# A change to a kernel

A Trainium2 kernel in Tile for eight cores. Each change is traced through the code before it is run; then its result is given, and at the end why.

## The inputs

From the reference program:

~~~python
kernel_name = 'mk_adaln_d1_jaxref_r4_60af2d'
~~~

The reference program's inputs, by name, type and shape, before any split over the cores:

~~~text
L0_attn_x: bfloat16 [4, 2048, 256]
L0_attn_Wq: bfloat16 [256, 256]
L0_attn_Wk: bfloat16 [256, 256]
L0_attn_Wv: bfloat16 [256, 256]
L0_attn_Wo: bfloat16 [256, 256]
L0_attn_bo: bfloat16 [256]
L0_attn_proj: bfloat16 [16, 64, 16]
L0_ffn_router_prob: bfloat16 [4, 512, 4]
L0_ffn_norm_w: bfloat16 [256]
L0_ffn_norm_b: bfloat16 [256]
L0_ffn_q_w: bfloat16 [256, 256]
L0_ffn_q_b: bfloat16 [256]
L0_ffn_k_w: bfloat16 [256, 256]
L0_ffn_k_b: bfloat16 [256]
L0_ffn_v_w: bfloat16 [256, 256]
L0_ffn_v_b: bfloat16 [256]
L0_ffn_o_w: bfloat16 [256, 256]
L0_ffn_o_b: bfloat16 [256]
L0_c: bfloat16 [4, 256]
L0_wmod: bfloat16 [256, 1536]
~~~

## The kernel

This version passes the check below.

~~~python
import numpy as np
import ml_dtypes
import concourse.bass as bass
from concourse import mybir
from concourse.libnrt import (
    TRN2_NUM_CORES_PER_NODE,
    PhysicalAddress,
    get_dma_mask_from_physical,
    logical_to_physical_core_id,
)
BF = mybir.dt.bfloat16
F32 = mybir.dt.float32
ALU = mybir.AluOpType
ACTF = mybir.ActivationFunctionType
AX = mybir.AxisListType
ET = mybir.EngineType
GAMMA = 0.7
EPS_F = 1e-6
EPS_LN = 1e-5
QBLOCKS = [(0, 512), (512, 256), (768, 256)]
def input_shard_spec():
    return {
        "L0_attn_x": (("core_a", "core_b"), "hbm", None),
        "L0_c": (("core_a", "core_b"), None),
    }
def _const_bf16():
    ident = np.eye(128, dtype=np.float32)
    ind = np.zeros((128, 1024), np.float32)
    for h in range(16):
        ind[h, h * 64:(h + 1) * 64] = -1.0
        ind[16 + h, h * 64:(h + 1) * 64] = -1.0
    ind8 = np.zeros((128, 8), np.float32)
    for h in range(8):
        ind8[h * 16:(h + 1) * 16, h] = 0.5
    m2 = np.zeros((128, 34), np.float32)
    m2[0:64, 0:16] = 1.0
    m2[64:128, 16:32] = 1.0
    m2[0:64, 32] = 1.0
    m2[64:128, 33] = 1.0
    return np.concatenate([ident, ind, ind8, m2], axis=1).astype(ml_dtypes.bfloat16)
def _const_f32():
    p = np.arange(128)
    out = np.zeros((8, 128, 15 + 512), np.float32)
    within = np.where(p < 32, p, np.where((p >= 64) & (p < 96), p - 32, 10000))
    main = (within < 64)
    for r in range(8):
        for seg in range(2):
            m = 256 >> (2 * (r % 2) + seg)
            for c in range(2):
                out[r, :, seg * 2 + c] = (c * 128 + p) < m
            for pair in range(4):
                out[r, :, 4 + seg * 4 + pair] = (pair * 64 + within) < m
            out[r, :, 15 + seg * 256:15 + (seg + 1) * 256] = (np.arange(256) < m)[None, :]
        out[r, :, 12] = main
        out[r, :, 13] = np.where(main, -3.0e38, 0.0)
        out[r, :, 14] = np.where(main, GAMMA, -2.0 * GAMMA)
    return out
def _phys(rank_logical, node_id_4):
    return logical_to_physical_core_id(rank_logical, node_id_4, trn_type="TRN2")
def _engines(src, dst, count):
    free = get_dma_mask_from_physical(src, dst)
    mine = [e for e in range(16) if free >> e & 1][:count]
    return sum(1 << e for e in mine), len(mine)
def kernel(tc, ins, outs):
    nc = tc.nc
    out = outs[0]
    node = TRN2_NUM_CORES_PER_NODE
    cb_t = nc.inline_tensor(_const_bf16(), name="cst_b")
    cf_t = nc.inline_tensor(_const_f32(), name="cst_f")
    IN = {k.replace("L0_", ""): v for k, v in ins.items()}
    NB = len(QBLOCKS)
    with (
        tc.sbuf_pool(name="sb", bufs=1) as sb,
        tc.sbuf_pool(name="wk", bufs=2) as wk,
        tc.psum_pool(name="ps", bufs=2) as ps,
    ):
        KVloc = sb.tile([128, 8, 33], F32, name="KVloc")
        KVrem = sb.tile([128, 8, 33], F32, name="KVrem")
        KL = [sb.tile([128, 4, 512], BF, name=f"KL{g}") for g in range(2)]
        KR = [sb.tile([128, 4, 512], BF, name=f"KR{g}") for g in range(2)]
        VL = [sb.tile([128, 4, 8, 64], BF, name=f"VL{g}") for g in range(2)]
        VR = [sb.tile([128, 4, 8, 64], BF, name=f"VR{g}") for g in range(2)]
        OUTS = [sb.tile([128, n // 128, 256], BF, name=f"OUT{j}") for j, (_, n) in enumerate(QBLOCKS)]
        OREC = [nc.dram_tensor(f"orec{j}", [8, n // 128, 128, 256], BF) for j, (_, n) in enumerate(QBLOCKS)]
        coll = tc.collective(
            replica_groups=[list(range(8))],
            shared_outs=[KVrem[:]] + [t[:] for t in KR + VR + OREC],
            sems=3 + NB,
        )
        with coll as cc:
            s_kv, s_g0, s_g1 = cc.sems[:3]
            s_out = cc.sems[3:]
            def big(name="big"):
                return ps.tile([128, 1024], F32, tag="big", name=name)
            def mm(name="mm"):
                return ps.tile([128, 512], F32, tag="mm", name=name)
            def mmb(name="mmb"):
                return ps.tile([128, 512], BF, tag="mm", name=name)
            def acc(name="acc"):
                return ps.tile([128, 512], F32, tag="acc", name=name)
            nc.scalar.preload_act_table_set("natural_log_exp_and_others")
            X = sb.tile([128, 8, 256], BF, name="X")
            xv = IN["attn_x"][0].rearrange("(t p) d -> p t d", p=128)
            CBI = sb.tile([128, 128], BF, name="CBI")
            CB = sb.tile([128, 1066], BF, name="CB")
            CF = sb.tile([128, 527], F32, name="CF")
            WN = {}
            def load_w(eng, key):
                t = sb.tile([128, 2, 256], BF, name="wn_" + key)
                eng.dma_start(out=t[:], in_=IN[key].rearrange("(c p) d -> p c d", p=128))
                WN[key] = t
            nc.sync.dma_start(out=X[:, 0:4, :], in_=xv[:, 0:4, :])
            cT = sb.tile([128, 2], BF, name="cT")
            nc.scalar.dma_start(out=cT[:], in_=IN["c"][0].rearrange("(k p) -> p k", p=128))
            nc.scalar.dma_start(out=X[:, 4:8, :], in_=xv[:, 4:8, :])
            nc.sync.dma_start(out=CBI[:], in_=cb_t[:, 0:128])
            load_w(nc.sync, "attn_Wk")
            WM = sb.tile([128, 2, 1536], BF, name="WM")
            wmv = IN["wmod"].rearrange("(k p) n -> p k n", p=128)
            PJ = sb.tile([128, 8, 16], BF, name="PJ")
            nc.scalar.dma_start(
                out=PJ[:],
                in_=IN["attn_proj"].rearrange("h m d -> (h m) d").rearrange("(j p) d -> p j d", p=128),
            )
            nc.sync.dma_start(out=WM[:, :, 0:512], in_=wmv[:, :, 0:512])
            nc.sync.dma_start(out=CB[:], in_=cb_t[:, 128:1194])
            load_w(nc.sync, "attn_Wv")
            load_w(nc.sync, "attn_Wq")
            nc.sync.dma_start(out=WM[:, :, 512:1536], in_=wmv[:, :, 512:1536])
            load_w(nc.sync, "attn_Wo")
            pid = nc.sync.partition_id()
            nc.sync.dma_start(out=CF[:], in_=cf_t[bass.ds(pid, 1), :, :].rearrange("o p f -> (o p) f"))
            BO = sb.tile([128, 256], BF, name="BO")
            OB = sb.tile([128, 256], BF, name="OB")
            nc.sync.dma_start(out=BO[:], in_=IN["attn_bo"][:].unsqueeze(0).to_broadcast([128, 256]))
            NWC = sb.tile([128, 2], BF, name="NWC")
            NBC = sb.tile([128, 2], BF, name="NBC")
            nc.sync.dma_start(out=NWC[:], in_=IN["ffn_norm_w"].rearrange("(k p) -> p k", p=128))
            nc.sync.dma_start(out=NBC[:], in_=IN["ffn_norm_b"].rearrange("(k p) -> p k", p=128))
            for key in ("ffn_k_w", "ffn_q_w", "ffn_v_w", "ffn_o_w"):
                load_w(nc.sync, key)
            nc.sync.dma_start(out=OB[:], in_=IN["ffn_o_b"][:].unsqueeze(0).to_broadcast([128, 256]))
            QBb = sb.tile([128, 4], BF, name="QBb")
            VBb = sb.tile([128, 4], BF, name="VBb")
            nc.gpsimd.memset(VBb[:], 0.0)
            qbv = IN["ffn_q_b"].rearrange("(r a d) -> a d r", a=2, d=32)
            vbv = IN["ffn_v_b"].rearrange("(r a d) -> a d r", a=2, d=32)
            for a in range(2):
                for du in range(2):
                    nc.sync.dma_start(out=QBb[a * 64 + du * 32:a * 64 + du * 32 + 32, :], in_=qbv[a])
                nc.sync.dma_start(out=VBb[a * 64:a * 64 + 32, :], in_=vbv[a])
            ident = CBI[:]
            IND = CB[:, 0:1024]
            IND8 = CB[:, 1024:1032]
            M2 = CB[:, 1032:1066]
            qlim = CF[:, 13:14]
            coef = CF[:, 14:15]
            PJN = sb.tile([128, 2, 4, 128], BF, name="PJN")
            nc.vector.memset(PJN[:], 0.0)
            epsT = sb.tile([128, 1], F32, name="epsT")
            nc.vector.memset(epsT[:], EPS_LN)
            ones_b = sb.tile([128, 128], BF, name="ones_b")
            nc.gpsimd.memset(ones_b[:], 1.0)
            ST = {}
            for nm in ("K", "Q"):
                ST[nm] = sb.tile([128, 1024], BF, name="ST" + nm)
                nc.vector.memset(ST[nm][:], 0.0)
            V1 = sb.tile([128, 8, 8, 33], BF, name="V1")
            nc.gpsimd.memset(V1[:, :, :, 32:33], 1.0)
            PJv = PJ[:].rearrange("p (c j) d -> p c j d", c=2)
            for j in range(4):
                for a in range(2):
                    nc.gpsimd.tensor_copy(
                        out=PJN[a * 64:a * 64 + 64, :, j, (2 * j + a) * 16:(2 * j + a) * 16 + 16],
                        in_=PJv[a * 64:a * 64 + 64, :, j, :],
                    )
            e0 = sb.tile([128, 2], F32, name="e0")
            sil = sb.tile([128, 2], BF, name="sil")
            nc.scalar.activation(e0[:], cT[:], ACTF.Exp, scale=-1.0)
            nc.vector.tensor_scalar(e0[:], e0[:], 1.0, None, ALU.add)
            nc.vector.reciprocal(e0[:], e0[:])
            nc.vector.tensor_tensor(sil[:], cT[:], e0[:], ALU.mult)
            WT = {}
            def wtrans(key):
                tp = mmb("tr_w")
                for ic in range(2):
                    for oc in range(2):
                        nc.tensor.transpose(
                            tp[:, ic * 256 + oc * 128:ic * 256 + (oc + 1) * 128],
                            WN[key][:, oc, ic * 128:(ic + 1) * 128], ident,
                        )
                return tp
            def wplain(key):
                tp = wtrans(key)
                t = sb.tile([128, 2, 256], BF, name="wt_" + key)
                nc.scalar.copy(t[:].rearrange("p a b -> p (a b)"), tp[:])
                WT[key] = t
            st6 = sb.tile([128, 8, 6], F32, name="st6")
            mv = sb.tile([128, 8, 2], F32, name="mv")
            rs = sb.tile([128, 8], F32, name="rs")
            xh = sb.tile([128, 8, 256], BF, name="xh", tag="xh")
            hT = [sb.tile([128, 1024], BF, name=f"hT{c}") for c in range(2)]
            def rstd(dst, var):
                nc.scalar.activation(dst, var, ACTF.Ln, bias=epsT[:])
                nc.scalar.activation(dst, dst, ACTF.Exp, scale=-0.5)
            MC = sb.tile([128, 4], F32, name="MC")
            def mod_cols():
                mc = mm("modc")
                for i in range(4):
                    for k in range(2):
                        nc.tensor.matmul(
                            mc[:, i:i + 1], WM[:, k, i * 128:(i + 1) * 128], sil[:, k:k + 1],
                            start=(k == 0), stop=(k == 1),
                        )
                nc.vector.tensor_copy(out=MC[:, 0:2], in_=mc[:, 0:2])
                nc.vector.tensor_scalar(MC[:, 2:4], mc[:, 2:4], 1.0, None, ALU.add)
            def ln1(g):
                for t in range(4 * g, 4 * g + 4):
                    nc.vector.bn_stats(st6[:, t, :], X[:, t, :])
                    nc.vector.bn_aggr(mv[:, t, :], st6[:, t, :])
                rstd(rs[:, 4 * g:4 * g + 4], mv[:, 4 * g:4 * g + 4, 1])
                for t in range(4 * g, 4 * g + 4):
                    nc.vector.tensor_scalar(
                        xh[:, t, :], X[:, t, :], mv[:, t, 0:1], rs[:, t:t + 1], ALU.subtract, ALU.mult
                    )
                if g == 0:
                    mod_cols()
                for c in range(2):
                    tp = mmb("tr_h")
                    for i in range(4):
                        nc.tensor.transpose(
                            tp[:, i * 128:(i + 1) * 128], xh[:, 4 * g + i, c * 128:(c + 1) * 128], ident
                        )
                    nc.scalar.activation(
                        hT[c][:, g * 512:(g + 1) * 512], tp[:], ACTF.Identity,
                        bias=MC[:, c:c + 1], scale=MC[:, 2 + c:3 + c],
                    )
            wplain("attn_Wk")
            ln1(0)
            ln1(1)
            PD = [sb.tile([128, 512], BF, name=f"PD{c}") for c in range(2)]
            for c in range(2):
                tp = mmb("tr_p")
                for j in range(4):
                    nc.tensor.transpose(tp[:, j * 128:(j + 1) * 128], PJN[:, c, j, :], ident)
                nc.scalar.copy(PD[c][:], tp[:])
            MX = {n: sb.tile([128, 8, 16], F32, name="MX" + n) for n in "KQ"}
            FT = {n: [sb.tile([128, 1024], BF, name=f"FT{n}{c}") for c in range(2)] for n in "KQ"}
            SQ = {n: [sb.tile([128, 1024], BF, name=f"SQ{n}{c}", tag=f"SQ{c}") for c in range(2)] for n in "KQ"}
            NN = {n: sb.tile([128, 8, 16], F32, name="NN" + n) for n in "KQ"}
            def proj_T(n, g):
                w = WT["attn_W" + n.lower()]
                sl = slice(g * 512, (g + 1) * 512)
                for c in range(2):
                    p = acc("pT") if n == "K" else mm("pT")
                    for ic in range(2):
                        nc.tensor.matmul(
                            p[:], w[:, ic, c * 128:(c + 1) * 128], hT[ic][:, sl],
                            start=(ic == 0), stop=(ic == 1),
                        )
                    nc.scalar.activation(FT[n][c][:, sl], p[:], ACTF.Copy, scale=0.25)
                    if n == "K":
                        nc.gpsimd.tensor_tensor(SQ[n][c][:, sl], FT[n][c][:, sl], FT[n][c][:, sl], ALU.mult)
                    else:
                        nc.scalar.activation(SQ[n][c][:, sl], p[:], ACTF.Square, scale=0.25)
                nn = mm("nn")
                for i in range(4):
                    t = 4 * g + i
                    for c in range(2):
                        nc.tensor.matmul(
                            nn[:, i * 16 + c * 8:i * 16 + c * 8 + 8],
                            SQ[n][c][:, t * 128:(t + 1) * 128], IND8, start=True, stop=True,
                        )
                nc.scalar.copy(NN[n][:, 4 * g:4 * g + 4, :], nn[:, 0:64].rearrange("p (t h) -> p t h", h=16))
            def pass1(n, t):
                b = big("xw1")
                for c in range(2):
                    nc.tensor.matmul(
                        b[:, c * 512:(c + 1) * 512], FT[n][c][:, t * 128:(t + 1) * 128], PD[c][:],
                        start=True, stop=True,
                    )
                nc.vector.tensor_reduce(
                    MX[n][:, t, :], b[:].rearrange("p (h m) -> p h m", m=64), AX.X, ALU.max
                )
            def shift(n, g):
                sh = wk.tile([128, 4, 16], F32, name="sh")
                shb = wk.tile([128, 4, 32], BF, name="shb")
                nc.gpsimd.tensor_tensor(
                    sh[:], MX[n][:, 4 * g:4 * g + 4, :], NN[n][:, 4 * g:4 * g + 4, :], ALU.add
                )
                nc.gpsimd.tensor_copy(out=shb[:, :, 0:16], in_=sh[:])
                nc.gpsimd.tensor_tensor(shb[:, :, 16:32], sh[:], shb[:, :, 0:16], ALU.subtract)
                tp = mmb("tr_s")
                for i in range(4):
                    nc.tensor.transpose(tp[0:32, i * 128:(i + 1) * 128], shb[:, i, :], ident)
                nc.scalar.copy(ST[n][0:32, g * 512:(g + 1) * 512], tp[0:32, :])
            def vproj(t2):
                p = mm("vp")
                for u in range(2):
                    t = 2 * t2 + u
                    for ic in range(2):
                        nc.tensor.matmul(
                            p[:, u * 256:(u + 1) * 256], hT[ic][:, t * 128:(t + 1) * 128], WT["attn_Wv"][:, ic, :],
                            start=(ic == 0), stop=(ic == 1),
                        )
                nc.scalar.copy(
                    V1[:, 2 * t2:2 * t2 + 2, :, 0:32], p[:].rearrange("p (t r d) -> p t r d", t=2, d=32)
                )
            def pass2K(t):
                b = big("xw2")
                for c in range(2):
                    nc.tensor.matmul(
                        b[:, c * 512:(c + 1) * 512], FT["K"][c][:, t * 128:(t + 1) * 128], PD[c][:],
                        start=True, stop=False,
                    )
                    nc.tensor.matmul(
                        b[:, c * 512:(c + 1) * 512], ST["K"][:, t * 128:(t + 1) * 128],
                        IND[:, c * 512:(c + 1) * 512], start=False, stop=True,
                    )
                ek = wk.tile([128, 1024], BF, name="ek")
                nc.scalar.activation(ek[:], b[:], ACTF.Exp)
                for p in range(8):
                    nc.tensor.matmul(
                        kvacc[:, p * 33:p * 33 + 33], ek[:, p * 128:(p + 1) * 128], V1[:, t, p, :],
                        start=(t == 0 and p == 0), stop=(t == 7 and p == 7), skip_group_check=True,
                    )
            silb = sb.tile([128, 2, 128], BF, name="silb")
            for k in range(2):
                nc.vector.tensor_copy(out=silb[:, k, :], in_=sil[:, k:k + 1].to_broadcast([128, 128]))
            MR = sb.tile([128, 4, 256], F32, name="MR")
            for s in range(2):
                mr = mm("modr")
                for k in range(2):
                    nc.tensor.matmul(
                        mr[:], silb[:, k, :], WM[:, k, 512 + s * 512:1024 + s * 512],
                        start=(k == 0), stop=(k == 1),
                    )
                nc.scalar.copy(MR[:, 2 * s:2 * s + 2, :].rearrange("p a b -> p (a b)"), mr[:])
            SBr = MR[:, 1, :]
            CB1 = sb.tile([128, 256], F32, name="CB1")
            nc.vector.tensor_scalar(CB1[:], MR[:, 2, :], 1.0, None, ALU.add)
            def clamp(i, name, eng):
                dst = sb.tile([128, 256], F32, name=name)
                sg = wk.tile([128, 256], F32, name="sg", bufs=1)
                ab = wk.tile([128, 256], F32, name="ab", bufs=1)
                eng.tensor_scalar(sg[:], MR[:, i, :], 0.0, 2.0, ALU.is_ge, ALU.mult)
                eng.tensor_scalar(sg[:], sg[:], -1.0, None, ALU.add)
                eng.tensor_tensor(ab[:], sg[:], MR[:, i, :], ALU.mult)
                eng.tensor_scalar(ab[:], ab[:], 0.25, None, ALU.max)
                eng.tensor_tensor(dst[:], sg[:], ab[:], ALU.mult)
                return dst
            GA = clamp(0, "GA", nc.vector)
            BOG = sb.tile([128, 256], F32, name="BOG")
            nc.gpsimd.tensor_tensor(BOG[:], BO[:], GA[:], ALU.mult)
            X1 = sb.tile([128, 8, 256], F32, name="X1")
            for t in range(8):
                nc.gpsimd.tensor_tensor(X1[:, t, :], X[:, t, :], BOG[:], ALU.add)
            proj_T("K", 0)
            for t in range(4):
                pass1("K", t)
            shift("K", 0)
            proj_T("K", 1)
            for t in range(4, 8):
                pass1("K", t)
            shift("K", 1)
            wplain("attn_Wv")
            wplain("attn_Wq")
            vproj(0)
            vproj(1)
            WOG = sb.tile([128, 2, 256], BF, name="WOG")
            tp = wtrans("attn_Wo")
            for ic in range(2):
                nc.vector.tensor_tensor(WOG[:, ic, :], tp[:, ic * 256:(ic + 1) * 256], GA[:], ALU.mult)
            NWM = sb.tile([128, 4], F32, name="NWM")
            NBM = sb.tile([128, 4], F32, name="NBM")
            nwf = sb.tile([128, 2], F32, name="nwf")
            nc.vector.tensor_copy(out=nwf[:], in_=NWC[:])
            for s in range(2):
                nc.vector.tensor_tensor(NWM[:, 2 * s:2 * s + 2], NWC[:], CF[:, 2 * s:2 * s + 2], ALU.mult)
                nc.vector.tensor_tensor(NBM[:, 2 * s:2 * s + 2], NBC[:], CF[:, 2 * s:2 * s + 2], ALU.mult)
            QB = sb.tile([128, 4], F32, name="QB")
            nc.vector.tensor_copy(out=QB[:], in_=QBb[:])
            WD = {}
            for key in ("ffn_k_w", "ffn_q_w"):
                tp = wtrans(key)
                t = sb.tile([128, 2, 512], BF, name="wd_" + key)
                tv = t[:].rearrange("p c (a u d) -> p (c a) u d", u=2, d=32)
                src = tp[:].rearrange("p (a d) -> p a d", d=32)
                nc.scalar.copy(tv[:, :, 0, :], src)
                nc.vector.tensor_copy(out=tv[:, :, 1, :], in_=src)
                WD[key] = t
            wplain("ffn_v_w")
            KW2 = sb.tile([128, 2, 512], BF, name="KW2", tag="kw2")
            for ic in range(2):
                nc.scalar.activation(
                    KW2[:, ic, :], WD["ffn_k_w"][:, ic, :], ACTF.Square, scale=nwf[:, ic:ic + 1]
                )
            sgp = mm("sig")
            for p in range(4):
                for ic in range(2):
                    nc.tensor.matmul(
                        sgp[:, p:p + 1], KW2[:, ic, p * 128:(p + 1) * 128], ones_b[:, 0:1],
                        start=(ic == 0), stop=(ic == 1),
                    )
            KBI = sb.tile([128, 4], F32, name="KBI")
            nc.vector.tensor_scalar(KBI[:], sgp[:, 0:4], 1e-30, None, ALU.add)
            nc.scalar.activation(KBI[:], KBI[:], ACTF.Ln)
            nc.scalar.activation(KBI[:], KBI[:], ACTF.Exp, scale=0.5)
            nc.vector.tensor_scalar(KBI[:], KBI[:], coef, None, ALU.mult)
            nc.vector.memset(WD["ffn_k_w"][:].rearrange("p c (a u d) -> p (c a) u d", u=2, d=32)[:, :, 1, :], 0.0)
            proj_T("Q", 0)
            kvacc = acc("kvacc")
            for t in range(4):
                pass2K(t)
                pass1("Q", t)
            shift("Q", 0)
            vproj(2)
            vproj(3)
            proj_T("Q", 1)
            for t in range(4, 8):
                pass2K(t)
                pass1("Q", t)
            shift("Q", 1)
            vs = acc("vs")
            for t in range(8):
                nc.tensor.matmul(
                    vs[:, 0:264], ones_b[:], V1[:, t, :, :].rearrange("p a b -> p (a b)"),
                    start=(t == 0), stop=(t == 7),
                )
            kvf = KVloc[:].rearrange("p a b -> p (a b)")
            nc.vector.tensor_scalar(kvf, vs[:, 0:264], EPS_F, None, ALU.mult)
            nc.vector.tensor_tensor(kvf, kvf, kvacc[:, 0:264], ALU.add)
            NE = 16
            def pair_send(transfers, sem):
                for arm in tc.SwitchCoreId([ET.Pool], n=4 * node):
                    lg = arm.logical
                    base = lg - lg % 8
                    me = arm.pa.phys
                    dst = _phys(base + ((lg % 8) ^ 1), arm.node_id_4)
                    mask, cnt = _engines(me, dst, NE)
                    assert cnt == NE, cnt
                    pa = PhysicalAddress.from_phys(dst)
                    for o, i in transfers:
                        cc.remote_dma(o, i, remote_sem=sem, pid=pa.pnc, routing_id=pa.rid, dma_engine_mask=mask)
            pair_send([(KVrem[:], KVloc[:])], s_kv)
            cc.wait_inc(s_kv, NE, acquire=[KVrem[:]])
            EQ = sb.tile([128, 8, 1024], BF, name="EQ")
            def pass2Q(g):
                sl = slice(g * 512, (g + 1) * 512)
                for p2 in range(4):
                    b = big("xwq")
                    for i in range(2):
                        p = 2 * p2 + i
                        c = p // 4
                        nc.tensor.matmul(
                            b[:, i * 512:(i + 1) * 512], PD[c][:, (p % 4) * 128:(p % 4 + 1) * 128],
                            FT["Q"][c][:, sl], start=True, stop=False,
                        )
                        nc.tensor.matmul(
                            b[:, i * 512:(i + 1) * 512], IND[:, p * 128:(p + 1) * 128],
                            ST["Q"][:, sl], start=False, stop=True,
                        )
                    nc.scalar.activation(
                        EQ[:, 2 * p2:2 * p2 + 2, sl], b[:].rearrange("p (a b) -> p a b", a=2), ACTF.Exp
                    )
            for g in range(2):
                nc.gpsimd.memset(VL[g][:, :, :, 32:64], 1.0)
            pass2Q(0)
            pass2Q(1)
            KVB = sb.tile([128, 8, 34], BF, name="KVB")
            KVE = sb.tile([128, 8, 34], BF, name="KVE")
            nc.vector.tensor_tensor(KVloc[:], KVloc[:], KVrem[:], ALU.add)
            nc.vector.tensor_tensor(
                KVB[:, :, 0:32], KVloc[:, :, 0:32], M2[:, 0:32].unsqueeze(1).to_broadcast([128, 8, 32]), ALU.mult
            )
            nc.vector.tensor_tensor(
                KVB[:, :, 32:34], KVloc[:, :, 32:33].to_broadcast([128, 8, 2]),
                M2[:, 32:34].unsqueeze(1).to_broadcast([128, 8, 2]), ALU.mult,
            )
            nc.vector.tensor_scalar(
                KVE[:].rearrange("p a b -> p (a b)"), KVB[:].rearrange("p a b -> p (a b)"), EPS_F, None, ALU.mult
            )
            H2 = sb.tile([128, 8, 256], F32, name="H2")
            Y2 = sb.tile([128, 8, 256], BF, name="Y2", tag="xh")
            sa1 = sb.tile([128, 8, 6], F32, name="sa1")
            ma1 = sb.tile([128, 8, 2], F32, name="ma1")
            ra1 = sb.tile([128, 8], F32, name="ra1")
            sa2 = sb.tile([128, 8, 6], F32, name="sa2")
            ma2 = sb.tile([128, 8, 2], F32, name="ma2")
            ra2 = sb.tile([128, 8], F32, name="ra2")
            XN = [[sb.tile([128, 512], BF, name=f"XN{g}{c}") for c in range(2)] for g in range(2)]
            QA = [sb.tile([128, 4, 512], BF, name=f"QA{g}") for g in range(2)]
            def attn1(t):
                a = acc("nd") if t < 4 else mm("nd")
                for p in range(8):
                    nc.tensor.matmul(
                        a[:, p * 34:(p + 1) * 34], EQ[:, p, t * 128:(t + 1) * 128], KVB[:, p, :],
                        start=(p == 0), stop=False, skip_group_check=True,
                    )
                nc.tensor.matmul(
                    a[:, 0:272], ones_b[:], KVE[:].rearrange("p a b -> p (a b)"),
                    start=False, stop=True, skip_group_check=True,
                )
                av = a[:, 0:272].rearrange("p (r f) -> p r f", f=34)
                dn = wk.tile([128, 8, 2], F32, name="dn")
                nc.vector.tensor_scalar(dn[:], av[:, :, 32:34], 64.0 * EPS_F, None, ALU.add)
                nc.vector.reciprocal(dn[:], dn[:])
                at = wk.tile([128, 256], BF, name="at")
                nc.vector.tensor_tensor(
                    at[:].rearrange("p (r a d) -> p r a d", a=2, d=16),
                    av[:, :, 0:32].rearrange("p r (a d) -> p r a d", a=2),
                    dn[:].unsqueeze(3).to_broadcast([128, 8, 2, 16]), ALU.mult,
                )
                tp = mmb("tr_a")
                for c in range(2):
                    nc.tensor.transpose(tp[:, c * 128:(c + 1) * 128], at[:, c * 128:(c + 1) * 128], ident)
                aT = wk.tile([128, 256], BF, name="aT")
                nc.scalar.copy(aT[:], tp[:, 0:256])
                wo = mm("wo")
                for c in range(2):
                    nc.tensor.matmul(
                        wo[:, 0:256], aT[:, c * 128:(c + 1) * 128], WOG[:, c, :], start=(c == 0), stop=(c == 1)
                    )
                nc.vector.tensor_tensor(X1[:, t, :], wo[:, 0:256], X1[:, t, :], ALU.add)
                nc.vector.bn_stats(sa1[:, t, :], X1[:, t, :])
                nc.vector.bn_aggr(ma1[:, t, :], sa1[:, t, :])
                rstd(ra1[:, t:t + 1], ma1[:, t, 1:2])
                nc.vector.scalar_tensor_tensor(
                    H2[:, t, :], X1[:, t, :], ma1[:, t, 0:1], CB1[:], ALU.subtract, ALU.mult
                )
                nc.vector.scalar_tensor_tensor(
                    H2[:, t, :], H2[:, t, :], ra1[:, t:t + 1], SBr, ALU.mult, ALU.add
                )
                nc.vector.bn_stats(sa2[:, t, :], H2[:, t, :])
                nc.vector.bn_aggr(ma2[:, t, :], sa2[:, t, :])
                rstd(ra2[:, t:t + 1], ma2[:, t, 1:2])
                nc.vector.tensor_scalar(
                    Y2[:, t, :], H2[:, t, :], ma2[:, t, 0:1], ra2[:, t:t + 1], ALU.subtract, ALU.mult
                )
            def qkv(g):
                for c in range(2):
                    tp = mmb("tr_y")
                    for i in range(4):
                        nc.tensor.transpose(
                            tp[:, i * 128:(i + 1) * 128], Y2[:, 4 * g + i, c * 128:(c + 1) * 128], ident
                        )
                    if g == 0 and c == 0:
                        nc.scalar.activation(
                            XN[g][c][:], tp[:], ACTF.Identity,
                            bias=NBM[:, 2 * g + c:2 * g + c + 1], scale=NWM[:, 2 * g + c:2 * g + c + 1],
                        )
                    else:
                        nc.vector.tensor_scalar(
                            XN[g][c][:], tp[:], NWM[:, 2 * g + c:2 * g + c + 1],
                            NBM[:, 2 * g + c:2 * g + c + 1], ALU.mult, ALU.add,
                        )
                def kq(p):
                    if g == 0:
                        b = big("qk")
                        m = [b[:, 0:512], b[:, 512:1024]]
                    else:
                        m = [mm("qk1")[:], mm("qk2")[:]]
                    for i, key in enumerate(("ffn_k_w", "ffn_q_w")):
                        for ic in range(2):
                            nc.tensor.matmul(
                                m[i], WD[key][:, ic, p * 128:(p + 1) * 128], XN[g][ic][:],
                                start=(ic == 0), stop=(ic == 1),
                            )
                    if g == 0:
                        nc.scalar.activation(KL[g][:, p, :], m[0], ACTF.Identity, bias=KBI[:, p:p + 1])
                    else:
                        nc.vector.tensor_scalar(KL[g][:, p, :], m[0], KBI[:, p:p + 1], None, ALU.add)
                    nc.vector.tensor_scalar(QA[g][:, p, :], m[1], QB[:, p:p + 1], qlim, ALU.add, ALU.max)
                def vv(i):
                    m = mm("v2")
                    for ic in range(2):
                        nc.tensor.matmul(
                            m[:, 0:256], XN[g][ic][:, i * 128:(i + 1) * 128], WT["ffn_v_w"][:, ic, :],
                            start=(ic == 0), stop=(ic == 1),
                        )
                    src = m[:, 0:256].rearrange("p (h d) -> p h d", d=32)
                    if g == 0:
                        nc.scalar.copy(VL[g][:, i, :, 0:32], src)
                    else:
                        nc.vector.tensor_copy(out=VL[g][:, i, :, 0:32], in_=src)
                for p in range(4):
                    kq(p)
                    vv(p)
                pair_send([(KR[g][:], KL[g][:]), (VR[g][:], VL[g][:])], (s_g0, s_g1)[g])
                cc.wait_inc((s_g0, s_g1)[g], 2 * NE, acquire=[KR[g][:], VR[g][:]])
            for t in range(4):
                attn1(t)
            qkv(0)
            for t in range(4, 8):
                attn1(t)
            qkv(1)
            OT = [sb.tile([128, 4, n], BF, name=f"OT{j}") for j, (_, n) in enumerate(QBLOCKS)]
            PART = [sb.tile([128, 512], F32, name=f"PART{p}") for p in range(4)]
            OWS = []
            RC = []
            def out_weights():
                late = sb.tile([128, 1], BF, name="late")
                gate = nc.gpsimd.tensor_copy(out=late[:], in_=QA[1][:, 3, 0:1])
                with tc.issue_after(gate.ins):
                    for j in range(NB):
                        nc.gpsimd.memset(OT[j][:], 0.0)
                    out_weights_body()
            def out_weights_body():
                GB = clamp(3, "GB", nc.gpsimd)
                GBM = [sb.tile([128, 256], F32, name=f"GBM{s}") for s in range(2)]
                for s in range(2):
                    nc.gpsimd.tensor_tensor(GBM[s][:], GB[:], CF[:, 15 + s * 256:15 + (s + 1) * 256], ALU.mult)
                    OWS.append(sb.tile([128, 4, 256], BF, name=f"OWS{s}"))
                    RC.append(sb.tile([128, 256], F32, name=f"RC{s}"))
                OWN = sb.tile([128, 2, 512], BF, name="OWN", tag="kw2")
                nc.gpsimd.memset(OWN[:], 0.0)
                nc.gpsimd.tensor_copy(
                    out=OWN[:].rearrange("p c (a u d) -> p (c a) u d", u=2, d=32)[:, :, 0, :],
                    in_=WN["ffn_o_w"][:].rearrange("p c (a d) -> p (c a) d", d=32),
                )
                for p2 in range(2):
                    tp = mmb("tr_o")
                    for i in range(2):
                        for oc in range(2):
                            nc.tensor.transpose(
                                tp[:, i * 256 + oc * 128:i * 256 + (oc + 1) * 128],
                                OWN[:, oc, (2 * p2 + i) * 128:(2 * p2 + i + 1) * 128], ident,
                            )
                    for i in range(2):
                        for s in range(2):
                            p = 2 * p2 + i
                            nc.vector.scalar_tensor_tensor(
                                OWS[s][:, p, :], tp[:, i * 256:(i + 1) * 256],
                                CF[:, 4 + s * 4 + p:5 + s * 4 + p], GBM[s][:], ALU.mult, ALU.mult,
                            )
                VBB = sb.tile([128, 4, 128], BF, name="VBB")
                for p in range(4):
                    nc.gpsimd.tensor_copy(out=VBB[:, p, :], in_=VBb[:, p:p + 1].to_broadcast([128, 128]))
                for s in range(2):
                    rp = mm("rc")
                    for p in range(4):
                        nc.tensor.matmul(
                            rp[:, 0:256], VBB[:, p, :], OWS[s][:, p, :], start=(p == 0), stop=(p == 3)
                        )
                    nc.gpsimd.tensor_tensor(RC[s][:], OB[:], GBM[s][:], ALU.mult)
                    nc.vector.tensor_tensor(RC[s][:], RC[s][:], rp[:, 0:256], ALU.add)
                for t in range(8):
                    nc.gpsimd.tensor_tensor(H2[:, t, :], H2[:, t, :], GB[:], ALU.mult)
                    nc.gpsimd.tensor_tensor(X1[:, t, :], X1[:, t, :], H2[:, t, :], ALU.add)
                    nc.gpsimd.tensor_tensor(X1[:, t, :], X1[:, t, :], RC[t // 4][:], ALU.add)
            LOC0 = [(0, 0, i) for i in range(4)]
            REM0 = [(1, 0, i) for i in range(4)]
            LATE = [(0, 1, i) for i in range(4)] + [(1, 1, i) for i in range(4)]
            steps = []
            def add_steps(j, p, kbs, first, last, kind):
                n = QBLOCKS[j][1]
                m = 512 // n
                for i in range(0, len(kbs), m):
                    steps.append(
                        dict(j=j, p=p, kbs=kbs[i:i + m], start=first and i == 0,
                             stop=last and i + m >= len(kbs), kind=kind)
                    )
            for p in (0, 2):
                add_steps(0, p, LOC0, True, False, 0)
                add_steps(0, p + 1, LOC0, True, False, 0)
                add_steps(0, p, REM0, False, True, 0)
                add_steps(0, p + 1, REM0, False, True, 0)
            for p in range(4):
                add_steps(0, p, LATE, True, True, 1)
            for j in range(1, NB):
                for p in range(4):
                    add_steps(j, p, LOC0 + REM0 + LATE, True, True, 2)
            accs = {}
            def emit_qk(st):
                j, p, n = st["j"], st["p"], QBLOCKS[st["j"]][1]
                q0 = QBLOCKS[j][0]
                g, qs = q0 // 512, slice(q0 % 512, q0 % 512 + n)
                b = big("sc")
                for i, (rem, kg, kk) in enumerate(st["kbs"]):
                    Ks = (KL, KR)[rem][kg]
                    for ab in range(2):
                        rows = slice(ab * 64, ab * 64 + 64)
                        nc.tensor.matmul(
                            b[:, ab * 512 + i * n:ab * 512 + (i + 1) * n], Ks[rows, p, kk * 128:(kk + 1) * 128],
                            QA[g][rows, p, qs], start=True, stop=True, skip_group_check=True,
                        )
                st["b"] = b
            def emit_exp(st):
                P = wk.tile([128, 1024], BF, name="P", bufs=3)
                nc.scalar.activation(P[:], st["b"][:], ACTF.Exp, scale=0.0625)
                st["P"] = P
            def emit_pv(st):
                j, p, n = st["j"], st["p"], QBLOCKS[st["j"]][1]
                if st["start"]:
                    accs[p] = acc("pv")
                a = accs[p]
                for i, (rem, kg, kk) in enumerate(st["kbs"]):
                    Vs = (VL, VR)[rem][kg]
                    for ab in range(2):
                        nc.tensor.matmul(
                            a[ab * 64:ab * 64 + 64, 0:n], Vs[:, kk, 2 * p + ab, :],
                            st["P"][:, ab * 512 + i * n:ab * 512 + (i + 1) * n],
                            start=st["start"] and i == 0, stop=st["stop"] and i == len(st["kbs"]) - 1,
                            skip_group_check=True,
                        )
                if not st["stop"]:
                    return
                if st["kind"] == 0:
                    nc.vector.tensor_copy(out=PART[p][:], in_=a[:])
                    return
                if st["kind"] == 1:
                    nc.vector.tensor_tensor(PART[p][:], PART[p][:], a[:], ALU.add)
                    a = PART[p]
                R = wk.tile([128, 512], F32, name="R")
                nc.vector.reciprocal(R[:, 0:n], a[:, 0:n])
                for ab in range(2):
                    o = ab * 64
                    nc.vector.tensor_tensor(
                        OT[j][o:o + 32, p, :], a[o:o + 32, 0:n], R[o + 32:o + 64, 0:n], ALU.mult
                    )
                if p == 3:
                    finish_block(j)
            def finish_block(j):
                q0, n = QBLOCKS[j]
                g = q0 // 512
                for i in range(n // 128):
                    m = mm("op")
                    for p in range(4):
                        nc.tensor.matmul(
                            m[:, 0:256], OT[j][:, p, i * 128:(i + 1) * 128], OWS[g][:, p, :],
                            start=(p == 0), stop=(p == 3),
                        )
                    nc.vector.tensor_tensor(OUTS[j][:, i, :], m[:, 0:256], X1[:, q0 // 128 + i, :], ALU.add)
                NEO = 16
                for arm in tc.SwitchCoreId([ET.Pool], n=4 * node):
                    lg = arm.logical
                    r = lg % 8
                    dst = _phys(lg - r, arm.node_id_4)
                    if r == 0:
                        total = sum(
                            _engines(_phys(lg + s, arm.node_id_4), dst, NEO)[1] for s in range(1, 8)
                        )
                        cc.wait_inc(s_out[j], total, acquire=[OREC[j][:]])
                        continue
                    mask, cnt = _engines(arm.pa.phys, dst, NEO)
                    pa = PhysicalAddress.from_phys(dst)
                    cc.remote_dma(
                        OREC[j][r].rearrange("t p d -> p t d"), OUTS[j][:], remote_sem=s_out[j],
                        pid=pa.pnc, routing_id=pa.rid, dma_engine_mask=mask,
                    )
                ov = out.rearrange("b (u s) d -> (b u) s d", u=2)[:, q0:q0 + n, :]
                for arm in tc.SwitchCoreId([ET.SP], n=4 * node):
                    if arm.logical % 8 != 0:
                        continue
                    nc.sync.dma_start(out=ov[0].rearrange("(t p) d -> p t d", p=128), in_=OUTS[j][:])
                    nc.sync.dma_start(
                        out=ov[1:8], in_=OREC[j][1:8].rearrange("r t p d -> r (t p) d")
                    )
            emit_qk(steps[0])
            emit_qk(steps[1])
            for i, st in enumerate(steps):
                emit_exp(st)
                if i + 2 < len(steps):
                    emit_qk(steps[i + 2])
                emit_pv(st)
                if i == 16:
                    out_weights()
~~~

## The check

Each version is built for the chip and then run in the instruction-level simulator with its race detector on. The run must end, and the outputs must be finite and agree with the reference within bounds. A version can fail by a data race, a semaphore race, a deadlock, NaN or inf, wrong values, a read of memory that it has not written, or a refusal by the build. The simulator fills memory that was never written with NaN and refuses most reads of bytes that still belong to an earlier tile. Tile gives a tile its slot at its first write; tiles of one tag take their slots in the order in which the code first writes them, while other ready work may be reordered; a deadlock over slots is found when the kernel is built.

## Change 1, to the kernel above

~~~diff
--- before.py
+++ after.py
@@ -93,11 +93,11 @@
             def big(name="big"):
                 return ps.tile([128, 1024], F32, tag="big", name=name)
             def mm(name="mm"):
-                return ps.tile([128, 512], F32, tag="mm", name=name)
+                return ps.tile([128, 512], F32, tag="s", name=name, bufs=4)
             def mmb(name="mmb"):
-                return ps.tile([128, 512], BF, tag="mm", name=name)
+                return ps.tile([128, 512], BF, tag="s", name=name, bufs=4)
             def acc(name="acc"):
-                return ps.tile([128, 512], F32, tag="acc", name=name)
+                return ps.tile([128, 512], F32, tag="s", name=name, bufs=4)
             nc.scalar.preload_act_table_set("natural_log_exp_and_others")
             X = sb.tile([128, 8, 256], BF, name="X")
             xv = IN["attn_x"][0].rearrange("(t p) d -> p t d", p=128)
@@ -273,15 +273,23 @@
                         )
                 nc.scalar.copy(NN[n][:, 4 * g:4 * g + 4, :], nn[:, 0:64].rearrange("p (t h) -> p t h", h=16))
             def pass1(n, t):
-                b = big("xw1")
+                if n == "K":
+                    b = big("xw1")
+                    hs = [b[:, 0:512], b[:, 512:1024]]
+                else:
+                    hs = [mm("xw1a")[:], mm("xw1b")[:]]
                 for c in range(2):
                     nc.tensor.matmul(
-                        b[:, c * 512:(c + 1) * 512], FT[n][c][:, t * 128:(t + 1) * 128], PD[c][:],
-                        start=True, stop=True,
-                    )
-                nc.vector.tensor_reduce(
-                    MX[n][:, t, :], b[:].rearrange("p (h m) -> p h m", m=64), AX.X, ALU.max
-                )
+                        hs[c], FT[n][c][:, t * 128:(t + 1) * 128], PD[c][:], start=True, stop=True,
+                    )
+                    if n == "Q":
+                        nc.vector.tensor_reduce(
+                            MX[n][:, t, c * 8:c * 8 + 8], hs[c].rearrange("p (h m) -> p h m", m=64), AX.X, ALU.max
+                        )
+                if n == "K":
+                    nc.vector.tensor_reduce(
+                        MX[n][:, t, :], b[:].rearrange("p (h m) -> p h m", m=64), AX.X, ALU.max
+                    )
             def shift(n, g):
                 sh = wk.tile([128, 4, 16], F32, name="sh")
                 shb = wk.tile([128, 4, 32], BF, name="shb")
@@ -365,8 +373,65 @@
             shift("K", 1)
             wplain("attn_Wv")
             wplain("attn_Wq")
-            vproj(0)
-            vproj(1)
+            kvacc = acc("kvacc")
+            for t in range(8):
+                if t % 2 == 0:
+                    vproj(t // 2)
+                pass2K(t)
+                if t == 0:
+                    proj_T("Q", 0)
+                elif t == 4:
+                    proj_T("Q", 1)
+                    shift("Q", 0)
+                if t > 0:
+                    pass1("Q", t - 1)
+            pass1("Q", 7)
+            shift("Q", 1)
+            vs = acc("vs")
+            for t in range(8):
+                nc.tensor.matmul(
+                    vs[:, 0:264], ones_b[:], V1[:, t, :, :].rearrange("p a b -> p (a b)"),
+                    start=(t == 0), stop=(t == 7),
+                )
+            kvf = KVloc[:].rearrange("p a b -> p (a b)")
+            nc.vector.tensor_scalar(kvf, vs[:, 0:264], EPS_F, None, ALU.mult)
+            nc.vector.tensor_tensor(kvf, kvf, kvacc[:, 0:264], ALU.add)
+            NE = 16
+            def pair_send(transfers, sem):
+                for arm in tc.SwitchCoreId([ET.Pool], n=4 * node):
+                    lg = arm.logical
+                    base = lg - lg % 8
+                    me = arm.pa.phys
+                    dst = _phys(base + ((lg % 8) ^ 1), arm.node_id_4)
+                    mask, cnt = _engines(me, dst, NE)
+                    assert cnt == NE, cnt
+                    pa = PhysicalAddress.from_phys(dst)
+                    for o, i in transfers:
+                        cc.remote_dma(o, i, remote_sem=sem, pid=pa.pnc, routing_id=pa.rid, dma_engine_mask=mask)
+            pair_send([(KVrem[:], KVloc[:])], s_kv)
+            cc.wait_inc(s_kv, NE, acquire=[KVrem[:]])
+            EQ = sb.tile([128, 8, 1024], BF, name="EQ")
+            def pass2Q(g):
+                sl = slice(g * 512, (g + 1) * 512)
+                for p2 in range(4):
+                    b = big("xwq")
+                    for i in range(2):
+                        p = 2 * p2 + i
+                        c = p // 4
+                        nc.tensor.matmul(
+                            b[:, i * 512:(i + 1) * 512], PD[c][:, (p % 4) * 128:(p % 4 + 1) * 128],
+                            FT["Q"][c][:, sl], start=True, stop=False,
+                        )
+                        nc.tensor.matmul(
+                            b[:, i * 512:(i + 1) * 512], IND[:, p * 128:(p + 1) * 128],
+                            ST["Q"][:, sl], start=False, stop=True,
+                        )
+                    nc.scalar.activation(
+                        EQ[:, 2 * p2:2 * p2 + 2, sl], b[:].rearrange("p (a b) -> p a b", a=2), ACTF.Exp
+                    )
+            for g in range(2):
+                nc.gpsimd.memset(VL[g][:, :, :, 32:64], 1.0)
+            pass2Q(0)
             WOG = sb.tile([128, 2, 256], BF, name="WOG")
             tp = wtrans("attn_Wo")
             for ic in range(2):
@@ -408,65 +473,6 @@
             nc.scalar.activation(KBI[:], KBI[:], ACTF.Exp, scale=0.5)
             nc.vector.tensor_scalar(KBI[:], KBI[:], coef, None, ALU.mult)
             nc.vector.memset(WD["ffn_k_w"][:].rearrange("p c (a u d) -> p (c a) u d", u=2, d=32)[:, :, 1, :], 0.0)
-            proj_T("Q", 0)
-            kvacc = acc("kvacc")
-            for t in range(4):
-                pass2K(t)
-                pass1("Q", t)
-            shift("Q", 0)
-            vproj(2)
-            vproj(3)
-            proj_T("Q", 1)
-            for t in range(4, 8):
-                pass2K(t)
-                pass1("Q", t)
-            shift("Q", 1)
-            vs = acc("vs")
-            for t in range(8):
-                nc.tensor.matmul(
-                    vs[:, 0:264], ones_b[:], V1[:, t, :, :].rearrange("p a b -> p (a b)"),
-                    start=(t == 0), stop=(t == 7),
-                )
-            kvf = KVloc[:].rearrange("p a b -> p (a b)")
-            nc.vector.tensor_scalar(kvf, vs[:, 0:264], EPS_F, None, ALU.mult)
-            nc.vector.tensor_tensor(kvf, kvf, kvacc[:, 0:264], ALU.add)
-            NE = 16
-            def pair_send(transfers, sem):
-                for arm in tc.SwitchCoreId([ET.Pool], n=4 * node):
-                    lg = arm.logical
-                    base = lg - lg % 8
-                    me = arm.pa.phys
-                    dst = _phys(base + ((lg % 8) ^ 1), arm.node_id_4)
-                    mask, cnt = _engines(me, dst, NE)
-                    assert cnt == NE, cnt
-                    pa = PhysicalAddress.from_phys(dst)
-                    for o, i in transfers:
-                        cc.remote_dma(o, i, remote_sem=sem, pid=pa.pnc, routing_id=pa.rid, dma_engine_mask=mask)
-            pair_send([(KVrem[:], KVloc[:])], s_kv)
-            cc.wait_inc(s_kv, NE, acquire=[KVrem[:]])
-            EQ = sb.tile([128, 8, 1024], BF, name="EQ")
-            def pass2Q(g):
-                sl = slice(g * 512, (g + 1) * 512)
-                for p2 in range(4):
-                    b = big("xwq")
-                    for i in range(2):
-                        p = 2 * p2 + i
-                        c = p // 4
-                        nc.tensor.matmul(
-                            b[:, i * 512:(i + 1) * 512], PD[c][:, (p % 4) * 128:(p % 4 + 1) * 128],
-                            FT["Q"][c][:, sl], start=True, stop=False,
-                        )
-                        nc.tensor.matmul(
-                            b[:, i * 512:(i + 1) * 512], IND[:, p * 128:(p + 1) * 128],
-                            ST["Q"][:, sl], start=False, stop=True,
-                        )
-                    nc.scalar.activation(
-                        EQ[:, 2 * p2:2 * p2 + 2, sl], b[:].rearrange("p (a b) -> p a b", a=2), ACTF.Exp
-                    )
-            for g in range(2):
-                nc.gpsimd.memset(VL[g][:, :, :, 32:64], 1.0)
-            pass2Q(0)
-            pass2Q(1)
             KVB = sb.tile([128, 8, 34], BF, name="KVB")
             KVE = sb.tile([128, 8, 34], BF, name="KVE")
             nc.vector.tensor_tensor(KVloc[:], KVloc[:], KVrem[:], ALU.add)
@@ -590,6 +596,7 @@
                 cc.wait_inc((s_g0, s_g1)[g], 2 * NE, acquire=[KR[g][:], VR[g][:]])
             for t in range(4):
                 attn1(t)
+            pass2Q(1)
             qkv(0)
             for t in range(4, 8):
                 attn1(t)
~~~

### Trace

1. The hunks in order.
 - Hunk 1: `mm`, `mmb` and `acc` now all use tag `"s"` with `bufs=4`. Tags `"mm"` and `"acc"` (2 each) go away, and `"big"` stays at 2 slots of two banks.
 - Hunk 2: `pass1("Q", t)` takes two `mm` tiles and makes two 8-head reduces into `MX["Q"][:, t, 0:8]` and `[:, t, 8:16]`. The K form keeps `big`.
 - Hunk 3: `vproj`, `pass2K`, `proj_T("Q", …)`, `pass1("Q", …)` and `shift("Q", …)` are rewoven into a single `for t in range(8)` loop, followed by `vs`, `kvf`, `pair_send`, `EQ`, the `VL` memsets and `pass2Q(0)`. All of this now precedes `WOG`.
 - Hunk 4: the old order and `pass2Q(1)` are removed.
 - Hunk 5: `pass2Q(1)` goes between `attn1(3)` and `qkv(0)`.

2. Does PSUM still fit? `big` is 1024 fp32, so 4 KiB or two banks, times 2 slots is 4 banks. Tag `"s"` is 512 fp32, one bank, times 4 is 4 banks. The sum is 8 of 8 banks per partition, the same total as the earlier 4 + 2 + 2. The bf16 tiles are 1 KiB and are padded to a bank. It fits.

3. Can `kvacc` jam tag `"s"`? `kvacc = acc("kvacc")` is called before the loop, but its slot comes with its first write, inside `pass2K(0)`, after `vproj(0)` has written `vp`. It then holds one slot up to `nc.vector.tensor_tensor(kvf, kvf, kvacc[:, 0:264], ALU.add)`. Three slots remain for the tiles in between: `vp`, `pT`, `nn`, `xw1a`, `xw1b`, `tr_s` and `vs`. Each has readers that depend on nothing later in the tag: `vp` is freed by a scalar copy, `pT` by Copy and Square, and `nn` by its copy. `vs` is released at the `tensor_scalar`, with `kvacc` still held, so at most two long holders exist. Slots are drawn from a free pool, so one held slot does not block the others. No cycle appears.

4. Is the tag safe later? In the `steps` loop `accs[p]` and `accs[p+1]` are open together for p = 0, 1 and then 2, 3, which is two slots. At i == 16 `out_weights()` adds `tr_o` and `rc`, each read at once by Vector. Step indices: kind 0 gives 16 steps (0..15), so step 16 is the first LATE step for p = 0; it holds 8 key blocks at one per step, so one accumulator is open. The `op` tiles are read by Vector into `OUTS`. Two or more slots stay free, so this closes.

5. Operands of the new `pass1`. `hs[c]` for Q is a whole [128, 512] fp32 tile in one bank. The matmul writes 512 columns, the bank limit. The reduce reads PSUM through one tensor input, `(h m)` with m = 64 gives 8 heads, and its output is `MX[n][:, t, c * 8:c * 8 + 8]`, eight elements in SBUF. Legal, and the c = 0 and c = 1 slices cover 0:16.

6. Now the loop by hand.
 - t = 0: `vproj(0)` fills `V1` tiles 0 and 1; `pass2K(0)` reads `V1[:, 0, …]`; `proj_T("Q", 0)` fills `FT["Q"]` columns 0:512 and `NN["Q"][:, 0:4]`; no `pass1`.
 - t = 1: `pass2K(1)`, then `pass1("Q", 0)` writes `MX["Q"][:, 0, :]`.
 - t = 2: `vproj(1)` fills tiles 2 and 3, `pass2K(2)`, `pass1("Q", 1)`.
 - t = 3: `pass2K(3)`, `pass1("Q", 2)` writes `MX["Q"][:, 2, :]`.
 - t = 4: `vproj(2)`, `pass2K(4)`, `proj_T("Q", 1)`, `shift("Q", 0)`, and only then `if t > 0: pass1("Q", t - 1)`, that is `pass1("Q", 3)`.
 - t = 7: `pass2K(7)`, `pass1("Q", 6)`. After the loop come `pass1("Q", 7)` and `shift("Q", 1)`.

7. Does `shift("Q", 0)` at t = 4 have all its inputs? It executes `nc.gpsimd.tensor_tensor(sh[:], MX[n][:, 4 * g:4 * g + 4, :], NN[n][:, 4 * g:4 * g + 4, :], ALU.add)` with g = 0, so it reads `MX["Q"]` tiles 0, 1, 2 and 3. Tiles 0 to 2 were written at t = 1, 2 and 3. Tile 3 is written only by `pass1("Q", 3)`, which the code places after this call in the same trip.

8. Could any other line write `MX["Q"][:, 3, :]` earlier? `MX = {n: sb.tile([128, 8, 16], F32, name="MX" + n) for n in "KQ"}` makes one tile per name, with no memset. The sole writer is the reduce in `pass1`. Dependencies follow the order in which the code issues accesses, so the later write is ordered after the read, as write-after-read. The scheduler cannot move it ahead, and nothing races. Every schedule therefore reads 16 columns, 64 bytes per partition, that nothing has written.

9. What follows from that read? The unwritten columns hold NaN, so `sh[:, 3, :]` becomes NaN, then `shb[:, 3, :]`, then the fourth transpose block, then `ST["Q"][0:32, 384:512]`. `pass2Q(0)` multiplies these by `IND`, so `EQ` columns 384:512 are NaN, and `attn1(3)` carries them into `X1` tile 3 and the output. The read itself comes first. The old order had `pass1("Q", t)` for t = 0..3 complete before `shift("Q", 0)`.

10. The second half: `shift("Q", 1)` stands after `pass1("Q", 7)`, and tiles 4 to 7 are written at t = 5, 6, 7 and after the loop. `NN["Q"][:, 4:8]` is written by `proj_T("Q", 1)` at t = 4. This half is complete.

11. Remaining places.
 - `vproj` at t = 4 and 6 fills `V1` tiles 4, 5 and 6, 7 before `pass2K(4..7)`, so `vs` sees all eight.
 - `SQ["Q"]` shares slots with `SQ["K"]`, whose last read is in `proj_T("K", 1)`, earlier.
 - `WT["attn_Wq"]` and `WT["attn_Wv"]` are made by `wplain` before the loop.
 - `kvacc` uses `start=(t == 0 and p == 0)` in a bank of its own. The first matmul clears the bits and the others at t = 0 overwrite on clear bits, as the Trainium skill states on its PSUM page.
 - `pass2Q(1)` writes `EQ` columns 512:1024 before `attn1(4)` and reads only `FT["Q"]`, `PD`, `IND` and `ST["Q"]`, all earlier.
 - `pair_send` on `s_kv` keeps its one `wait_inc`, and `KVrem` is first read after it.

12. Weighing. The slot, bank and semaphore questions close. The one fault is certain on every schedule: `shift("Q", 0)` consumes `MX["Q"][:, 3, :]` before `pass1("Q", 3)` produces it. The forecast is a failure as a read of never-written memory. If the fault is noticed only through its value, it would be reported as NaN.

Verdict before the run: it reads memory that it has not written, or goes out of bounds (chance of passing: 3 in 100).

### Result

The version read memory that it had not written, or went out of bounds.

~~~text
concourse.bass_interp.WorkerFailure: Worker process crashed during simulation: 1 (exit code 1), 2 (exit code 1), 3 (exit code 1), 4 (exit code 1), 5 (exit code 1), 6 (exit code 1), 7 (exit code 1), 8 (exit code 1)
Worker 1 raised RuntimeError: Attempt to read data for sbuf tensor MXQ_289 (id: 59) accessed memory that's partially uninitialized
(The other workers' errors are in this exception's `raised`, and on stderr.)
~~~

## Trying a fix

Step 7 found this fault. `MXQ_289` is `MX["Q"]`: the add in `shift("Q", 0)` reads tiles 0 to 3 while tile 3 still awaits `pass1("Q", 3)`, hence "partially uninitialized". The repair must put that call after the write; `shift("Q", 1)` already stands correctly.

~~~diff
--- before.py
+++ after.py
@@ -383,7 +383,8 @@
                 elif t == 4:
                     proj_T("Q", 1)
-                    shift("Q", 0)
                 if t > 0:
                     pass1("Q", t - 1)
+                if t == 4:
+                    shift("Q", 0)
             pass1("Q", 7)
             shift("Q", 1)
~~~

At t = 4 both reduces of `pass1("Q", 3)` now precede `shift("Q", 0)`, so all 64 columns it reads are written, and `ST["Q"]` is still filled before `pass2Q(0)`. No tile is added. Tag `"s"` keeps four slots: `kvacc` holds one, and `xw1a`, `xw1b` and `tr_s` are each freed by their own reader. What remains is a fault in the shared tag or the rewoven order that the early stop hid, which seems unlikely. Chance of passing: 91 in 100.

The patched version passed the check.

The run confirms the order: the check passes once all four tiles are written before the shift; the patched version was not run on a chip. The patch cures the fault. It keeps the rewoven loop, the shared tag and the split reduces, and gives up only the place of `shift("Q", 0)` ahead of `pass1("Q", 3)`, which was never sound. `shift("Q", 1)` needs no mending.

## Why change 1 failed

Tile keeps each pair of accesses to the same bytes, at least one of them a write, in the order in which the code makes them. It never moves a producer ahead of a consumer that the code calls first. So the add stays ahead of the reduces that write tile 3, and the check's stated refusal of unwritten memory turned that read into an error. Before the change, the call after the loop over tiles 0 to 3 protected the read.

A chip (not run) would be harmed too: the shift for query tile 3 would come from whatever bytes SBUF held, and the true maxima would arrive after their use.

The trace in hindsight. The forecast was right. Step 7 decided it by setting the read of tiles 0 to 3 against the trips that write them; step 8 shut out another writer, and step 6 had already listed the order.

Two side remarks are false, both in step 4. The first: "each read at once by Vector" for `tr_o` and `rc`. The Vector reads of `tr_o` need `GBM[s]`, built on GpSimd behind the `late` gate, and the add that reads `rp` needs `RC[s]`, written by GpSimd from `OB` and `GBM[s]`. The second: "kind 0 gives 16 steps (0..15), so step 16 is the first LATE step for p = 0". Each trip of `for p in (0, 2)` makes four `add_steps` calls of 4 steps, so kind 0 gives 32 steps (0..31); step 16 is the first `LOC0` step for p = 2, and `accs[3]` joins `accs[2]` at step 20. The conclusion there, that no slot jams, survives both: two open accumulators leave two of the four slots.

The first result settles the read of `MX["Q"]`. A deadlock over slots is found when the kernel is built, so the first version, which reached the simulator, had already borne out steps 3 and 4 on that point; the patched version was built too, and its pass, in the simulator only, shows no further fault that the early stop hid.

To carry over. When a loop is rewoven so that a producer runs one trip late (`pass1("Q", t - 1)`), list for each group consumer the trip and the place within the trip where its last element is written, and check that the consumer's call stands after it.
